# A change to a kernel

A Trainium2 kernel in Tile for eight cores. Each change is traced through the code before it is run; then its result is given, and at the end why.

## The inputs

From the reference program:

~~~python
kernel_name = 'mk_decoder_preln_d1_seqx_r2_2f8133'
~~~

The reference program's inputs, by name, type and shape, before any split over the cores:

~~~text
x: bfloat16 [32, 256, 512]
ctx_1024: bfloat16 [32, 256, 512]
L0_xattn_w_sim: bfloat16 [1536]
L0_xattn_b_sim: bfloat16 [1]
L0_xattn_W_qv: bfloat16 [2048, 512]
L0_xattn_b_qv: bfloat16 [512]
L0_ffn_W_r: bfloat16 [512, 512]
L0_ffn_W_k: bfloat16 [512, 512]
L0_ffn_W_v: bfloat16 [512, 512]
L0_ffn_mu_r: bfloat16 [512]
L0_ffn_mu_k: bfloat16 [512]
~~~

## The kernel

This version passes the check below.

~~~python
import math
import concourse.bass as bass
import concourse.tile as tile
from concourse import mybir
from concourse.libnrt import PhysicalAddress, get_dma_mask_from_physical, logical_to_physical_core_id
BF = mybir.dt.bfloat16
F32 = mybir.dt.float32
ALU = mybir.AluOpType
ACTF = mybir.ActivationFunctionType
AX = mybir.AxisListType
NB = 4
LATE = 7.25
PENALTY = 1.0
P = 128
D = 512
H = 16
HD = 32
SC = 1.0 / math.sqrt(HD)
SHIFT = 45.0
SAFE = 1.015
ALL = ("core_a", "core_b", "hbm")
def input_shard_spec():
    return {"x": (ALL, None, None), "ctx_1024": (ALL, None, None)}
class Tmp:
    def __init__(self, pool, shape, dtype, tag, bufs):
        self.args, self.tag, self.bufs, self.tile = (pool, shape, dtype), tag, bufs, None
        self.users, self.index = [], None
    def get(self):
        if self.tile is None:
            pool, shape, dtype = self.args
            self.tile = pool.tile(shape, dtype, name=self.tag, bufs=self.bufs)
        return self.tile
    def __getitem__(self, k):
        return self.get()[k]
class Plan:
    def __init__(self, start):
        self.ops, self.writer, self.readers, self.start = [], {}, {}, start
    def op(self, eng, us, reads, writes, tiles, fn, other=None, late=0.0):
        n = len(self.ops)
        deps = set()
        for k in list(reads) + list(writes):
            if k in self.writer:
                deps.add(self.writer[k])
        for k in writes:
            deps.update(self.readers.pop(k, ()))
            self.writer[k] = n
        for k in reads:
            self.readers.setdefault(k, []).append(n)
        for t in tiles:
            t.users.append(n)
        deps.discard(n)
        self.ops.append(dict(eng=eng, us=us, deps=deps, tiles=tiles, fn=fn, late=late, ways=[(eng, us, fn)] + ([other] if other else [])))
    def run(self):
        ops = self.ops
        succ = [[] for _ in ops]
        for n, o in enumerate(ops):
            for d in o["deps"]:
                succ[d].append(n)
        path = [0.0] * len(ops)
        for n in reversed(range(len(ops))):
            path[n] = ops[n]["us"] + max([path[m] + 0.19 for m in succ[n]], default=0.0)
        prio = [path[n] - ops[n]["late"] for n in range(len(ops))]
        end = [None] * len(ops)
        missing = [len(o["deps"]) for o in ops]
        ready = [0.0] * len(ops)
        todo = {n for n in range(len(ops)) if not missing[n]}
        free = dict(self.start)
        slots, order = {}, []
        def slot_time(n):
            want = {}
            for x in ops[n]["tiles"]:
                if x.index is None:
                    want[x.tag] = want.get(x.tag, 0) + 1
            t = 0.0
            for tag, k in want.items():
                bufs = max(x.bufs for x in ops[n]["tiles"] if x.tag == tag)
                frees = slots.get(tag)
                if frees is None:
                    frees = slots[tag] = [0.0] * bufs
                done = sorted(f for f in frees if f is not None)
                if len(done) < k:
                    return None
                t = max(t, done[k - 1])
            return t
        while len(order) < len(ops):
            best = None
            for n in todo:
                s = slot_time(n)
                if s is None:
                    continue
                r = max(ready[n], s)
                w = min(ops[n]["ways"], key=lambda w: max(r, free[w[0]]) + w[1] + (PENALTY if w is not ops[n]["ways"][0] else 0.0))
                key = (max(r, free[w[0]]), -prio[n], n)
                if best is None or key < best[0]:
                    best = key, w
            assert best is not None, "tile slots deadlock"
            (t, _, n), way = best
            o = ops[n]
            o["eng"], o["us"], o["fn"] = way
            todo.discard(n)
            end[n] = free[o["eng"]] = t + o["us"]
            for x in o["tiles"]:
                fr = slots[x.tag]
                if x.index is None:
                    x.index = fr.index(min(f for f in fr if f is not None))
                    fr[x.index], x.left, x.last = None, len(x.users), 0.0
                x.left, x.last = x.left - 1, max(x.last, end[n])
                if not x.left:
                    fr[x.index] = x.last + 0.1
            order.append(n)
            for m in succ[n]:
                lag = (0.0 if o["eng"] == "pe" else 0.06) if ops[m]["eng"] == o["eng"] else 0.19
                ready[m] = max(ready[m], end[n] + lag)
                missing[m] -= 1
                if not missing[m]:
                    todo.add(m)
        for n in order:
            ops[n]["fn"]()
        return max(end)
def kernel(tc, ins, outs):
    nc = tc.nc
    x, ctx = ins["x"], ins["ctx_1024"]
    out = outs[0]
    groups = [list(range(8))]
    with (
        tc.tile_pool(name="const", bufs=1) as cp,
        tc.tile_pool(name="work", bufs=2) as wp,
        tc.tile_pool(name="small", bufs=4) as sp,
        tc.tile_pool(name="psM", bufs=8, space=bass.MemoryType.PSUM) as psM,
    ):
        xin = [cp.tile([P, 2, D], BF, name=f"xin{b}") for b in range(NB)]
        cin = [cp.tile([P, 2, D], BF, name=f"cin{b}") for b in range(NB)]
        for b in range(NB):
            nc.sync.dma_start(out=xin[b][:], in_=x[b].rearrange("(i p) d -> p i d", p=P))
        rows = cp.tile([20, P], BF, name="rows")
        nc.scalar.dma_start(out=rows[0:12, :], in_=ins["L0_xattn_w_sim"][:].rearrange("(r p) -> r p", p=P))
        nc.scalar.dma_start(out=rows[12:16, :], in_=ins["L0_ffn_mu_r"][:].rearrange("(r p) -> r p", p=P))
        nc.scalar.dma_start(out=rows[16:20, :], in_=ins["L0_ffn_mu_k"][:].rearrange("(r p) -> r p", p=P))
        bq = cp.tile([1, D], BF, name="bq")
        nc.scalar.dma_start(out=bq[:], in_=ins["L0_xattn_b_qv"][:].rearrange("(r p) -> r p", r=1))
        bs = cp.tile([1, 1], BF, name="bs")
        nc.scalar.dma_start(out=bs[:], in_=ins["L0_xattn_b_sim"][:].rearrange("(r p) -> r p", r=1))
        wnat = {}
        for w in ("k", "r", "v"):
            wnat[w] = wp.tile([P, 4, D], BF, name="x1b", bufs=3)
            nc.sync.dma_start(out=wnat[w][:], in_=ins[f"L0_ffn_W_{w}"].rearrange("(k p) n -> p k n", p=P))
        for b in range(NB):
            nc.sync.dma_start(out=cin[b][:], in_=ctx[b].rearrange("(i p) d -> p i d", p=P))
        wq = cp.tile([P, 16, D], BF, name="wq")
        wqv = ins["L0_xattn_W_qv"].rearrange("(k p) n -> p k n", p=P)
        for s in range(4):
            nc.sync.dma_start(out=wq[:, 4 * s : 4 * s + 4, :], in_=wqv[:, 4 * s : 4 * s + 4, :])
        ident = cp.tile([P, P], BF, name="ident")
        identf = cp.tile([P, P], F32, name="identf")
        nc.vector.memset(ident[:], 1.0)
        nc.gpsimd.affine_select(out=ident[:], in_=ident[:], pattern=[[1, P]], compare_op=ALU.is_equal, fill=0.0, base=0, channel_multiplier=-1)
        nc.vector.tensor_copy(out=identf[:], in_=ident[:])
        nhalf = cp.tile([P, 2], F32, name="nhalf")
        nc.vector.memset(nhalf[:], -0.5)
        onesr = cp.tile([1, P], BF, name="onesr")
        nc.vector.memset(onesr[:], 1.0)
        onec = cp.tile([P, 1], F32, name="onec")
        nc.vector.memset(onec[:], 1.0)
        mT = cp.tile([P, NB, 256], BF, name="mT")
        nc.vector.memset(mT[:], -SHIFT / SC)
        v1 = [cp.tile([P, 2, H, HD + 1], BF, name=f"v1_{b}") for b in range(NB)]
        for b in range(NB):
            nc.vector.memset(v1[b][:, :, :, HD : HD + 1], 1.0)
        selc = cp.tile([P, 32], F32, name="selc")
        nc.vector.tensor_reduce(out=selc[:], in_=ident[:].rearrange("p (j q) -> p q j", j=4), axis=AX.X, op=ALU.add)
        sel = cp.tile([P, 4, P], BF, name="sel")
        nc.vector.tensor_copy(out=sel[:], in_=selc[:, 0:4].unsqueeze(2).to_broadcast([P, 4, P]))
        negmask = cp.tile([P, 2, 256], F32, name="negmask")
        nc.gpsimd.memset(negmask[:], 0.0)
        nc.gpsimd.affine_select(out=negmask[:], in_=negmask[:], pattern=[[128, 2], [-1, 256]], compare_op=ALU.is_ge, fill=-1e30, base=0, channel_multiplier=1)
        cols = cp.tile([P, 20], F32, name="cols")
        colb = cp.tile([P, 20], BF, name="colb")
        pt = psM.tile([P, 4, 256], BF, name="pm")
        nc.tensor.transpose(pt[:, 0, 0:20], rows[:], ident[0:20, 0:20])
        nc.vector.tensor_copy(out=cols[:], in_=pt[:, 0, 0:20])
        nc.vector.tensor_copy(out=colb[:], in_=pt[:, 0, 0:20])
        bqb = cp.tile([P, D], F32, name="bqb")
        pm = psM.tile([P, 512], F32, name="pm")
        nc.tensor.matmul(pm[:], lhsT=onesr[:], rhs=bq[:], start=True, stop=True)
        nc.scalar.copy(out=bqb[:], in_=pm[:])
        def copy(eng, dst, src):
            if eng == "act":
                nc.scalar.copy(out=dst, in_=src)
            else:
                nc.vector.tensor_copy(out=dst, in_=src)
        def transpose8(dst, src, eng=("act", "act"), whole=False):
            pt = psM.tile([P, 4, 256], BF, name="pm")
            for i in range(2):
                for c in range(4):
                    nc.tensor.transpose(pt[:, c, i * P : (i + 1) * P], src(i, c), ident[:])
                if not whole:
                    copy(eng[i], dst[:, :, i * P : (i + 1) * P], pt[:, :, i * P : (i + 1) * P])
            if whole:
                copy(eng[0], dst, pt[:])
        def ln_rstd(var, rs):
            nc.gpsimd.tensor_scalar(out=rs, in0=var, scalar1=1e-5, scalar2=None, op0=ALU.add)
            nc.gpsimd.tensor_tensor(out=rs, in0=rs, in1=nhalf[:, 0 : rs.shape[1]] if len(rs.shape) == 2 else nhalf[:].unsqueeze(1).to_broadcast([P, 2, 2]), op=ALU.pow)
        def ln_apply(src, dst, mv, rs, i):
            nc.vector.tensor_scalar(out=dst, in0=src, scalar1=mv[:, i, 0:1], scalar2=rs[:, i : i + 1], op0=ALU.subtract, op1=ALU.mult)
        def layernorm(src, dst):
            mv = sp.tile([P, 2, 2], F32, name="mv", bufs=6)
            rs = sp.tile([P, 2], F32, name="rs", bufs=6)
            for i in range(2):
                st = sp.tile([P, 6], F32, name="st")
                nc.vector.bn_stats(out=st[:], in_=src[:, i, :])
                nc.vector.bn_aggr(out=mv[:, i, :], in_=st[:])
            ln_rstd(mv[:, :, 1], rs[:])
            for i in range(2):
                ln_apply(src[:, i, :], dst[:, i, :], mv, rs, i)
        xT = [cp.tile([P, 4, 256], BF, name=f"xT{b}") for b in range(NB)]
        mv1 = cp.tile([P, NB, 2, 2], F32, name="mv1")
        rs1 = cp.tile([P, NB, 2], F32, name="rs1")
        for b in range(NB):
            for i in range(2):
                st = sp.tile([P, 6], F32, name="st")
                nc.vector.bn_stats(out=st[:], in_=xin[b][:, i, :])
                nc.vector.bn_aggr(out=mv1[:, b, i, :], in_=st[:])
            if b % 2:
                ln_rstd(mv1[:, b - 1 : b + 1, :, 1], rs1[:, b - 1 : b + 1])
        r2 = cp.tile([P, 2 * NB], F32, name="r2")
        rsf = rs1[:].rearrange("p b i -> p (b i)")
        nc.vector.tensor_tensor(out=r2[:], in0=rsf, in1=rsf, op=ALU.mult)
        nc.vector.tensor_tensor(out=r2[:], in0=r2[:], in1=mv1[:].rearrange("p b i s -> p (b i) s")[:, :, 1], op=ALU.mult)
        nc.vector.tensor_scalar(out=r2[:], in0=r2[:], scalar1=SAFE, scalar2=None, op0=ALU.is_le)
        ch = psM.tile([P, 512], F32, name="pm")
        nc.tensor.matmul(ch[0:1, 0 : 2 * NB], lhsT=onec[:], rhs=r2[:], start=True, stop=True)
        flag = cp.tile([1, 1], mybir.dt.int32, name="flag")
        fsum = cp.tile([1, 1], F32, name="fsum")
        nc.vector.tensor_reduce(out=fsum[:], in_=ch[0:1, 0 : 2 * NB], axis=AX.X, op=ALU.add)
        nc.vector.tensor_copy(out=flag[:], in_=fsum[:])
        nsafe = nc.values_load(flag[0:1, 0:1], engines=[mybir.EngineType.PE, mybir.EngineType.DVE], min_val=0, max_val=2 * NB * P)
        wT = {w: cp.tile([P, 4, D], BF, name=f"wT_{w}") for w in ("k", "r", "v")}
        xn = [wp.tile([P, 2, D], BF, name=("th", "ot")[b // 2]) for b in range(NB)]
        for b in range(NB):
            for i in range(2):
                ln_apply(xin[b][:, i, :], xn[b][:, i, :], mv1[:, b], rs1[:, b], i)
            transpose8(xT[b][:], lambda i, c: xn[b][:, i, c * P : (c + 1) * P], eng=("act", "dve"), whole=False)
        def values(b):
            for i in range(2):
                nc.gpsimd.tensor_copy(out=v1[b][:, i, :, 0:HD], in_=xn[b][:, i, :].rearrange("p (h e) -> p h e", h=H))
        ctxT = [cp.tile([P, 4, 256], BF, name=f"ctxT{b}") for b in range(NB)]
        with tc.If(nsafe < 2 * NB * P):
            for b in range(NB):
                mq = sp.tile([P, 2, 4, 32], F32, name="mq", bufs=1)
                nc.vector.memset(mq[:], 0.0)
                for h in range(H):
                    c, j = h // 4, h % 4
                    ps = psM.tile([P, 2, 256], F32, name="pm")
                    xs = xT[b][32 * j : 32 * j + 32, c, :]
                    for i in range(2):
                        nc.tensor.matmul(ps[:, i, :], lhsT=xs[:, i * P : (i + 1) * P], rhs=xs, start=True, stop=True)
                    sm = wp.tile([P, 2, 256], F32, name="df", bufs=1)
                    nc.vector.tensor_tensor(out=sm[:], in0=ps[:], in1=negmask[:], op=ALU.add)
                    nc.vector.tensor_reduce(out=mq[:, :, j, c], in_=sm[:], axis=AX.X, op=ALU.max)
                for i in range(2):
                    pm = psM.tile([P, 512], F32, name="pm")
                    nc.tensor.transpose(pm[:, 0:128], mq[:, i].rearrange("p a b -> p (a b)"), identf[:])
                    nc.vector.tensor_scalar(out=mT[:, b, i * 128 : (i + 1) * 128], in0=pm[:, 0:128], scalar1=-1.0, scalar2=None, op0=ALU.mult)
        gl = [cp.tile([P, 8, D], BF, name=f"gl{i}") for i in range(4)]
        outv = out.rearrange("(r b) (i p) d -> b i p r d", b=NB, p=P)
        for g in gl:
            nc.sync.dma_start(out=g[:, 1:8, :], in_=x[0, 0:P, :].unsqueeze(1).to_broadcast([P, 7, D]))
        plan = Plan(dict(pe=0.0, act=0.0, dve=0.0, pool=0.0, dma=0.0))
        def bank(shape, dtype):
            return Tmp(psM, shape, dtype, "pm", 8)
        def work(shape, name, bufs=2, dtype=BF):
            return Tmp(wp, shape, dtype, name, bufs)
        def small(shape, name, bufs=4, dtype=F32):
            return Tmp(sp, shape, dtype, name, bufs)
        def setup_ops(b):
            op = lambda *a, **k: plan.op(*a, late=LATE * b, **k)
            op("pool", 1.1, [], [("v1", b)], [], lambda: values(b))
            pt = bank([P, 4, 256], BF)
            def tr():
                for c in range(4):
                    for i in range(2):
                        nc.tensor.transpose(pt[:, c, i * P : (i + 1) * P], cin[b][:, i, c * P : (c + 1) * P], ident[:])
            op("pe", 0.6, [], [("ctx", b)], [pt], tr)
            op("act", 0.9, [("ctx", b)], [("ctxT", b)], [pt], lambda: nc.scalar.copy(out=ctxT[b][:], in_=pt[:]), other=("dve", 0.6, lambda: nc.vector.tensor_copy(out=ctxT[b][:], in_=pt[:])))
        def weight_ops():
            for w in ("k", "r", "v"):
                for hf in range(2):
                    pt = bank([P, 4, 256], BF)
                    def tr(w=w, hf=hf, pt=pt):
                        for c in range(4):
                            for i in range(2):
                                nc.tensor.transpose(pt[:, c, i * P : (i + 1) * P], wnat[w][:, 2 * hf + i, c * P : (c + 1) * P], ident[:])
                    def ev(w=w, hf=hf, pt=pt):
                        nc.scalar.mul(out=wT[w][:, :, hf * 256 : hf * 256 + 256], in_=pt[:], mul=0.5 if w == "v" else 1.0)
                    def ev2(w=w, hf=hf, pt=pt):
                        nc.vector.tensor_scalar(out=wT[w][:, :, hf * 256 : hf * 256 + 256], in0=pt[:], scalar1=0.5 if w == "v" else 1.0, scalar2=None, op0=ALU.mult)
                    plan.op("pe", 0.6, [], [("wt", w, hf)], [pt], tr)
                    plan.op("act", 0.9, [("wt", w, hf)], [("wT", w, hf)], [pt], ev, other=("dve", 0.6, ev2))
        def attention_ops(b):
            op = lambda *a, **k: plan.op(*a, late=LATE * b, **k)
            at = work([P, 2, H, HD], "at", 1)
            for c in range(4):
                ps = [Tmp(psM, [P, 512], F32, "pm", 8) for _ in range(4)]
                pT = [work([P, 3, 128], "pT", 8) for _ in range(4)]
                o, rc = bank([P, 2, 4, HD + 1], F32), small([P, 2, 4], "rc")
                def scores(c=c, ps=ps):
                    xs = [xT[b][32 * j : 32 * j + 32, c, :] for j in range(4)]
                    ms = [mT[32 * j : 32 * j + 4, b, :] for j in range(4)]
                    ss = [sel[32 * j : 32 * j + 4, c, :] for j in range(4)]
                    for lo, hi, k in ((0, 256, 0), (256, 384, 128)):
                        for j in range(4):
                            nc.tensor.matmul(ps[j][:, lo:hi], lhsT=xs[j][:, k : k + 128], rhs=xs[j][:, k:256], start=True, stop=False)
                        for j in range(4):
                            nc.tensor.matmul(ps[j][:, lo:hi], lhsT=ss[j], rhs=ms[j][:, k:256], start=False, stop=True)
                op("pe", 0.55, [], [("ps", b, c)], ps, scores)
                for j in range(4):
                    def ex(p=pT[j], q=ps[j]):
                        nc.scalar.activation(out=p[:].rearrange("p k q -> p (k q)"), in_=q[:, 0:384], func=ACTF.Exp, scale=SC)
                    def mask(p=pT[j]):
                        dg = p[:, 0:3:2, :]
                        nc.gpsimd.affine_select(out=dg, in_=dg, pattern=[[0, 2], [1, 128]], compare_op=ALU.is_ge, fill=0.0, base=0, channel_multiplier=-1)
                    op("act", 0.371, [("ps", b, c)], [("e", b, c, j)], [ps[j], pT[j]], ex)
                    op("pool", 0.351, [("e", b, c, j)], [("pT", b, c, j)], [pT[j]], mask)
                for jp in range(2):
                    def values_mm(c=c, jp=jp, o=o, pT=pT):
                        for j in (2 * jp, 2 * jp + 1):
                            for i, kk, kt in ((0, 0, 0), (1, 1, 0), (1, 2, 1)):
                                nc.tensor.matmul(o[:, i, j, :], lhsT=pT[j][:, kk, :], rhs=v1[b][:, kt, 4 * c + j, :], start=(kt == 0), stop=(i == kt))
                    op("pe", 0.25, [("pT", b, c, 2 * jp), ("pT", b, c, 2 * jp + 1), ("v1", b)], [("o", b, c, jp)], [o] + pT[2 * jp : 2 * jp + 2], values_mm)
                def norm(c=c, o=o, rc=rc):
                    nc.vector.reciprocal(out=rc[:], in_=o[:, :, :, HD])
                    nc.vector.tensor_tensor(out=at[:, :, 4 * c : 4 * c + 4, :], in0=o[:, :, :, 0:HD], in1=rc[:].unsqueeze(3).to_broadcast([P, 2, 4, HD]), op=ALU.mult)
                op("dve", 0.58, [("o", b, c, 0), ("o", b, c, 1)], [("at", b, c)], [o, rc, at], norm)
            op("dve", 0.6, [("at", b, c) for c in range(4)], [("x1", b)], [at], lambda: nc.vector.tensor_tensor(out=xin[b][:], in0=xin[b][:], in1=at[:].rearrange("p i h e -> p i (h e)"), op=ALU.add))
        def norm_ops(op, b, nm, src, dst, key):
            for i in range(2):
                st, mv, rs = small([P, 6], "st"), small([P, 2], "mv", 6), small([P, 1], "rs", 6)
                def stats(i=i, st=st, mv=mv):
                    nc.vector.bn_stats(out=st[:], in_=src[:, i, :])
                    nc.vector.bn_aggr(out=mv[:], in_=st[:])
                def root(mv=mv, rs=rs):
                    ln_rstd(mv[:, 1:2], rs[:])
                def apply(i=i, mv=mv, rs=rs):
                    nc.vector.tensor_scalar(out=dst[:, i, :], in0=src[:, i, :], scalar1=mv[:, 0:1], scalar2=rs[:], op0=ALU.subtract, op1=ALU.mult)
                tmp = [t for t in (src,) if isinstance(t, Tmp)]
                op("dve", 0.8, [key(i)], [(nm, "mv", b, i)], [st, mv] + tmp, stats)
                op("pool", 0.95, [(nm, "mv", b, i)], [(nm, "rs", b, i)], [mv, rs], root)
                op("dve", 0.33, [(nm, "rs", b, i)], [(nm, b, i)], [mv, rs, dst] + tmp, apply)
        def turn_ops(op, b, nm, src, dst, off):
            pt = bank([P, 4, 256], BF)
            for i in range(2):
                def tr(i=i):
                    for c in range(4):
                        nc.tensor.transpose(pt[:, c, i * P : (i + 1) * P], src[:, i, c * P : (c + 1) * P], ident[:])
                def ev(i=i):
                    nc.scalar.copy(out=dst[:, :, off + i * P : off + (i + 1) * P], in_=pt[:, :, i * P : (i + 1) * P])
                op("pe", 0.28, [(nm, b, i)], [(nm, "pt", b, i)], [src, pt], tr)
                def ev2(i=i):
                    nc.vector.tensor_copy(out=dst[:, :, off + i * P : off + (i + 1) * P], in_=pt[:, :, i * P : (i + 1) * P])
                op("act", 0.478, [(nm, "pt", b, i)], [(nm + "T", b, i)], [pt, dst], ev, other=("dve", 0.335, ev2))
        x2s = [work([P, 2, D], "x2") for _ in range(NB)]
        def xattn_ops(b):
            op = lambda *a, **k: plan.op(*a, late=LATE * b, **k)
            x1b = work([P, 2, D], "x1b", 3, F32)
            op("pool", 2.07, [("x1", b)], [("x1b", b)], [x1b], lambda: nc.gpsimd.tensor_tensor(out=x1b[:], in0=xin[b][:], in1=bqb[:].unsqueeze(1).to_broadcast([P, 2, D]), op=ALU.add), other=("dve", 1.15, lambda: nc.vector.tensor_tensor(out=x1b[:], in0=xin[b][:], in1=bqb[:].unsqueeze(1).to_broadcast([P, 2, D]), op=ALU.add)))
            enc, encT = work([P, 2, D], "enc"), work([P, 4, 256], "encT")
            norm_ops(op, b, "enc", xin[b], enc, lambda i: ("x1", b))
            turn_ops(op, b, "enc", enc, encT, 0)
            eT = [("encT", b, 0), ("encT", b, 1)]
            encS = work([P, 4, 256], "encS", 1)
            for c in range(4):
                op("dve", 0.26, eT, [("encS", b, c)], [encT, encS], lambda c=c: nc.vector.tensor_scalar(out=encS[:, c, :], in0=encT[:, c, :], scalar1=cols[:, 8 + c : 9 + c], scalar2=cols[:, 4 + c : 5 + c], op0=ALU.mult, op1=ALU.add))
            ch = bank([P, 512], F32)
            def rowdot():
                for i in range(2):
                    for c in range(4):
                        nc.tensor.matmul(ch[:, i : i + 1], lhsT=encT[:, c, i * P : (i + 1) * P], rhs=colb[:, c : c + 1], start=(c == 0), stop=False)
                    nc.tensor.matmul(ch[:, i : i + 1], lhsT=onesr[:], rhs=bs[:], start=False, stop=True)
            sim = bank([P, 512], F32)
            A, An, AT = work([P, 2, 256], "A", 1), work([P, 2, 256], "An", 1), work([P, 2, 256], "AT", 1)
            mx, nmx, sA, rA, m = [small([P, 2], n) for n in ("mx", "nmx", "sA", "rA", "m")]
            ptA = bank([P, 2, 256], BF)
            for i in range(2):
                def simm(i=i):
                    for c in range(4):
                        nc.tensor.matmul(sim[:, i * 256 : i * 256 + 256], lhsT=encS[:, c, i * P : (i + 1) * P], rhs=ctxT[b][:, c, :], start=(c == 0), stop=(c == 3))
                def rowmax(i=i):
                    nc.vector.reduce_max(out=mx[:, i : i + 1], in_=sim[:, i * 256 : i * 256 + 256], axis=AX.X)
                    nc.vector.tensor_scalar(out=nmx[:, i : i + 1], in0=mx[:, i : i + 1], scalar1=-1.0, scalar2=None, op0=ALU.mult)
                def ex(i=i):
                    nc.scalar.activation(out=A[:, i, :], in_=sim[:, i * 256 : i * 256 + 256], func=ACTF.Exp, bias=nmx[:, i : i + 1], accum_out=sA[:, i : i + 1])
                def scale(i=i):
                    nc.vector.reciprocal(out=rA[:, i : i + 1], in_=sA[:, i : i + 1])
                    nc.vector.tensor_scalar(out=An[:, i, :], in0=A[:, i, :], scalar1=rA[:, i : i + 1], scalar2=None, op0=ALU.mult)
                def tr(i=i):
                    for jt in range(2):
                        nc.tensor.transpose(ptA[:, jt, i * P : (i + 1) * P], An[:, i, jt * P : (jt + 1) * P], ident[:])
                op("pe", 0.56, [("encS", b, c) for c in range(4)] + [("ctxT", b)], [("sim", b, i)], [sim, encS], simm)
                op("dve", 0.53, [("sim", b, i)], [("mx", b, i)], [sim, mx, nmx], rowmax)
                op("act", 0.46, [("mx", b, i)], [("A", b, i)], [sim, nmx, A, sA], ex)
                op("dve", 0.4, [("A", b, i)], [("An", b, i)], [A, sA, rA, An], scale)
                op("pe", 0.16, [("An", b, i)], [("ptA", b, i)], [An, ptA], tr)
            op("dve", 0.33, [("ptA", b, 0), ("ptA", b, 1)], [("AT", b)], [ptA, AT], lambda: nc.vector.tensor_copy(out=AT[:], in_=ptA[:]))
            op("pe", 0.15, eT, [("ch", b)], [ch, encT], rowdot)
            op("dve", 0.08, [("ch", b), ("mx", b, 0), ("mx", b, 1)], [("m", b)], [ch, mx, m], lambda: nc.vector.tensor_tensor(out=m[:], in0=ch[:, 0:2], in1=mx[:], op=ALU.add))
            def row():
                for i in range(2):
                    nc.tensor.matmul(ch[0:1, 8 + i * P : 8 + (i + 1) * P], lhsT=m[:, i : i + 1], rhs=identf[:], start=True, stop=True)
            op("pe", 0.4, [("m", b)], [("ch", b)], [m, ch], row)
            nb, er, es, bt, hc = small([1, 2], "nb"), small([1, 256], "er", 2), small([1, 2], "es"), small([P, 2], "bt", 4, BF), small([P, 4], "hc")
            def topmax():
                nc.vector.reduce_max(out=nb[:, 0:1], in_=ch[0:1, 8:264], axis=AX.X)
                nc.vector.tensor_scalar(out=nb[:, 1:2], in0=nb[:, 0:1], scalar1=-1.0, scalar2=None, op0=ALU.mult)
            op("dve", 0.53, [("ch", b)], [("nb", b)], [ch, nb], topmax)
            op("act", 0.46, [("nb", b)], [("er", b)], [ch, nb, er, es], lambda: nc.scalar.activation(out=er[:], in_=ch[0:1, 8:264], func=ACTF.Exp, bias=nb[:, 1:2], accum_out=es[:, 0:1]))
            op("dve", 0.08, [("er", b)], [("es", b)], [es], lambda: nc.vector.reciprocal(out=es[:, 1:2], in_=es[:, 0:1]))
            def column():
                for i in range(2):
                    nc.tensor.matmul(ch[:, 300 + i : 301 + i], lhsT=er[:, i * P : (i + 1) * P], rhs=es[:, 1:2], start=True, stop=True)
            op("pe", 0.1, [("es", b)], [("ch", b)], [er, es, ch], column)
            op("dve", 0.07, [("ch", b)], [("bt", b)], [ch, bt], lambda: nc.vector.tensor_copy(out=bt[:], in_=ch[:, 300:302]))
            def context():
                for c in range(4):
                    for i in range(2):
                        nc.tensor.matmul(ch[:, 304 + c : 305 + c], lhsT=enc[:, i, c * P : (c + 1) * P], rhs=bt[:, i : i + 1], start=(i == 0), stop=(i == 1))
            op("pe", 0.15, [("bt", b), ("enc", b, 0), ("enc", b, 1)], [("ch", b)], [enc, bt, ch], context)
            op("dve", 0.07, [("ch", b)], [("hc", b)], [ch, hc], lambda: nc.vector.tensor_copy(out=hc[:], in_=ch[:, 304:308]))
            hqT, prod, w1 = work([P, 4, 256], "hqT", 1), work([P, 4, 256], "prod", 1), work([P, 4, D], "w1", 1)
            for c in range(4):
                op("act", 0.52, [("hc", b)], [("w4", b, c)], [hc, w1], lambda c=c: nc.scalar.mul(out=w1[:, c, :], in_=wq[:, 12 + c, :], mul=hc[:, c : c + 1]), other=("dve", 0.33, lambda c=c: nc.vector.tensor_scalar(out=w1[:, c, :], in0=wq[:, 12 + c, :], scalar1=hc[:, c : c + 1], scalar2=None, op0=ALU.mult)))
                op("dve", 0.335, [("w4", b, c)], [("w1", b, c)], [w1], lambda c=c: nc.vector.tensor_tensor(out=w1[:, c, :], in0=w1[:, c, :], in1=wq[:, c, :], op=ALU.add))
            for cc in range(2):
                pq = bank([P, 512], F32)
                sl = slice(2 * cc, 2 * cc + 2)
                def attend(cc=cc, pq=pq):
                    for k in range(2):
                        c = 2 * cc + k
                        for jt in range(2):
                            nc.tensor.matmul(pq[:, k * 256 : k * 256 + 256], lhsT=cin[b][:, jt, c * P : (c + 1) * P], rhs=AT[:, jt, :], start=(jt == 0), stop=(jt == 1))
                op("pe", 0.56, [("AT", b)], [("pq", b, cc)], [pq, AT], attend)
                op("act", 0.478, [("pq", b, cc)], [("hqT", b, cc)], [pq, hqT], lambda pq=pq, sl=sl: nc.scalar.copy(out=hqT[:, sl, :], in_=pq[:].rearrange("p (k t) -> p k t", k=2)), other=("dve", 0.6, lambda pq=pq, sl=sl: nc.vector.tensor_copy(out=hqT[:, sl, :], in_=pq[:].rearrange("p (k t) -> p k t", k=2))))
                op("dve", 0.335, [("hqT", b, cc)], [("prod", b, cc)], [hqT, encT, prod], lambda sl=sl: nc.vector.tensor_tensor(out=prod[:, sl, :], in0=encT[:, sl, :], in1=hqT[:, sl, :], op=ALU.mult))
            for i in range(2):
                pf = bank([P, 512], F32)
                need = ([("hqT", b, 0), ("hqT", b, 1)], [("prod", b, 0), ("prod", b, 1)], eT + [("w1", b, c) for c in range(4)])
                for s, f in enumerate((hqT, prod, encT)):
                    def feats(i=i, s=s, f=f, pf=pf):
                        for c in range(4):
                            w = w1[:, c, :] if s == 2 else wq[:, 4 + 4 * s + c, :]
                            nc.tensor.matmul(pf[:], lhsT=f[:, c, i * P : (i + 1) * P], rhs=w, start=(s == 0 and c == 0), stop=(s == 2 and c == 3))
                    op("pe", 1.07, need[s], [("pf", b, i)], [f, pf] + ([w1] if s == 2 else []), feats)
                op("dve", 0.62, [("pf", b, i), ("x1b", b)], [("x2", b, i)], [pf, x1b, x2s[b]], lambda i=i, pf=pf: nc.vector.tensor_tensor(out=x2s[b][:, i, :], in0=pf[:], in1=x1b[:, i, :], op=ALU.add))
        def ffn_ops(b):
            op = lambda *a, **k: plan.op(*a, late=LATE * b, **k)
            x2 = x2s[b]
            h, hT, df = work([P, 2, D], "h", 1), work([P, 4, 260], "hT", 1), work([P, 4, 256], "df", 1)
            norm_ops(op, b, "h", x2, h, lambda i: ("x2", b, i))
            op("pool", 0.05, [], [("hT0", b)], [hT], lambda: nc.gpsimd.memset(hT[:, :, 0:4], 0.0))
            turn_ops(op, b, "h", h, hT, 4)
            op("dve", 0.61, [("hT0", b), ("hT", b, 0), ("hT", b, 1)], [("df", b)], [hT, df], lambda: nc.vector.tensor_tensor(out=df[:], in0=hT[:, :, 4:260], in1=hT[:, :, 3:259], op=ALU.subtract))
            mk, mr = work([P, 4, 256], "mixk"), work([P, 4, 256], "mixr")
            for c in range(4):
                op("dve", 0.4, [("df", b)], [("mk", b, c)], [df, hT, mk], lambda c=c: nc.vector.scalar_tensor_tensor(out=mk[:, c, :], in0=df[:, c, :], scalar=cols[:, 16 + c : 17 + c], in1=hT[:, c, 3:259], op0=ALU.mult, op1=ALU.add))
            for c in range(4):
                op("act", 0.4, [("df", b)], [("mr", b, c)], [df, mr], lambda c=c: nc.scalar.mul(out=mr[:, c, :], in_=df[:, c, :], mul=cols[:, 12 + c : 13 + c]), other=("dve", 0.2, lambda c=c: nc.vector.tensor_scalar(out=mr[:, c, :], in0=df[:, c, :], scalar1=cols[:, 12 + c : 13 + c], scalar2=None, op0=ALU.mult)))
            op("dve", 0.61, [("mr", b, c) for c in range(4)], [("mr", b)], [mr, hT], lambda: nc.vector.tensor_tensor(out=mr[:], in0=mr[:], in1=hT[:, :, 3:259], op=ALU.add))
            ka, th, ot = work([P, 4, 256], "ka", 1), work([P, 2, D], "th"), work([P, 2, D], "ot")
            for cc in range(2):
                pk = bank([P, 512], F32)
                sl = slice(2 * cc, 2 * cc + 2)
                def keys(cc=cc, pk=pk):
                    for q in range(2):
                        for c in range(4):
                            nc.tensor.matmul(pk[:, q * 256 : q * 256 + 256], lhsT=wT["k"][:, c, (2 * cc + q) * P : (2 * cc + q + 1) * P], rhs=mk[:, c, :], start=(c == 0), stop=(c == 3))
                op("pe", 1.1, [("mk", b, c) for c in range(4)] + [("wT", "k", cc)], [("pk", b, cc)], [pk, mk], keys)
                op("act", 0.478, [("pk", b, cc)], [("kr", b, cc)], [pk, ka], lambda pk=pk, sl=sl: nc.scalar.activation(out=ka[:, sl, :], in_=pk[:].rearrange("p (k t) -> p k t", k=2), func=ACTF.Relu))
                op("dve", 0.335, [("kr", b, cc)], [("ka", b, cc)], [ka], lambda sl=sl: nc.vector.tensor_tensor(out=ka[:, sl, :], in0=ka[:, sl, :], in1=ka[:, sl, :], op=ALU.mult))
            for i in range(2):
                pz = bank([P, 512], F32)
                def gates(i=i, pz=pz):
                    for c in range(4):
                        nc.tensor.matmul(pz[:], lhsT=mr[:, c, i * P : (i + 1) * P], rhs=wT["r"][:, c, :], start=(c == 0), stop=(c == 3))
                op("pe", 1.07, [("mr", b), ("wT", "r", 0), ("wT", "r", 1)], [("pz", b, i)], [pz, mr], gates)
                op("act", 0.478, [("pz", b, i)], [("th", b, i)], [pz, th], lambda i=i, pz=pz: nc.scalar.activation(out=th[:, i, :], in_=pz[:], func=ACTF.Tanh, scale=0.5))
            for i in range(2):
                pv = bank([P, 512], F32)
                def vals(i=i, pv=pv):
                    for c in range(4):
                        nc.tensor.matmul(pv[:], lhsT=ka[:, c, i * P : (i + 1) * P], rhs=wT["v"][:, c, :], start=(c == 0), stop=(c == 3))
                def last(i=i, pv=pv):
                    nc.vector.scalar_tensor_tensor(out=ot[:, i, :], in0=th[:, i, :], scalar=1.0, in1=pv[:], op0=ALU.add, op1=ALU.mult)
                    nc.vector.tensor_tensor(out=ot[:, i, :], in0=ot[:, i, :], in1=x2[:, i, :], op=ALU.add)
                op("pe", 1.07, [("ka", b, 0), ("ka", b, 1), ("wT", "v", 0), ("wT", "v", 1)], [("pv", b, i)], [pv, ka], vals)
                op("dve", 1.06, [("pv", b, i), ("th", b, i)], [("ot", b, i)], [pv, th, x2, ot], last)
            def gather():
                land = gl[2 * (b % 2) : 2 * (b % 2) + 2]
                both = [g[:] for g in land]
                if b < 0:
                    with tc.collective(replica_groups=groups, shared_outs=both, sems=2) as col:
                        for i in range(2):
                            inc = col.remote_dma_broadcast_einops(land[i][:], ot[:, i, :], remote_sem=col.sems[i], repeat="R p f -> S p R f")
                            col.wait_inc(col.sems[i], inc, acquire=[land[i][:]])
                            nc.sync.dma_start(out=outv[b, i], in_=land[i][:])
                    return
                with tc.collective(replica_groups=groups, shared_outs=both, sems=3) as col:
                    passed = col.remote_sem_update_broadcast(col.sems[2]).ins
                    for arm in tc.SwitchCoreId([mybir.EngineType.Pool]):
                        logical, parity = arm.logical, arm.node_id_4
                        r = logical % 8
                        phys = [logical_to_physical_core_id(logical - r + k, parity, trn_type="TRN2") for k in range(8)]
                        masks = [get_dma_mask_from_physical(phys[k], phys[0]) for k in range(8)]
                        if r:
                            pa = PhysicalAddress.from_phys(phys[0], node_id=parity)
                            for i in range(2):
                                col.remote_dma(land[i][:, r, :], ot[:, i, :], remote_sem=col.sems[i], pid=pa.pnc, routing_id=pa.rid, dma_engine_mask=masks[r])
                        else:
                            for i in range(2):
                                col.wait_inc(col.sems[i], sum(bin(m).count("1") for m in masks[1:]), acquire=[land[i][:]])
                    col.wait_inc(col.sems[2], passed.remote_sem_inc(), acquire=both)
                    for i in range(2):
                        nc.sync.dma_start(out=outv[b, i, :, 0], in_=ot[:, i, :])
                        nc.sync.dma_start(out=outv[b, i, :, 1:8], in_=land[i][:, 1:8])
            op("pool", 3.5, [("ot", b, 0), ("ot", b, 1)], [("gather", b)], [ot], gather)
            op("dma", 6.6, [("gather", b)], [("out", b)], [ot], lambda: None)
        weight_ops()
        for b in range(NB):
            setup_ops(b)
            attention_ops(b)
            xattn_ops(b)
            ffn_ops(b)
        with tc.manual_schedule(engines={mybir.EngineType.PE, mybir.EngineType.Activation, mybir.EngineType.DVE, mybir.EngineType.Pool}):
            print("PLAN", plan.run())
~~~

## The check

Each version is built for the chip and then run in the instruction-level simulator with its race detector on. The run must end, and the outputs must be finite and agree with the reference within bounds. A version can fail by a data race, a semaphore race, a deadlock, NaN or inf, wrong values, a read of memory that it has not written, or a refusal by the build. The simulator fills memory that was never written with NaN and refuses most reads of bytes that still belong to an earlier tile. Tile gives a tile its slot at its first write; tiles of one tag take their slots in the order in which the code first writes them, while other ready work may be reordered; a deadlock over slots is found when the kernel is built. The race detector takes semaphore waits and drains, with what follows from them, as order. Queue order serves between TensorE's matmuls and transposes, except in the row-tile case below; on another engine it does not order a compute instruction's write after an earlier compute instruction's read, whatever the distance. It also counts as data races, when nothing orders them, two engines on one PSUM bank and 32-partition quadrant, reads included; two matmuls from different row tiles of one tiling mode into one bank and quadrant; and two Pool instructions in which different Q7 cores both read or both write the same 16 partitions, the cores being counted from each operand's start partition. A wait on an engine's compute instruction covers its earlier compute instructions. Most reads of SBUF or PSUM bytes last written under another tensor's name are refused, padding included.

## Change 1, to the kernel above

~~~diff
--- before.py
+++ after.py
@@ -11,6 +11,7 @@
 NB = 4
 LATE = 7.25
 PENALTY = 1.0
+COLD = 33.0
 P = 128
 D = 512
 H = 16
@@ -97,6 +98,8 @@
             (t, _, n), way = best
             o = ops[n]
             o["eng"], o["us"], o["fn"] = way
+            if o["eng"] == "pe" and t < COLD:
+                o["us"] *= 1.7
             todo.discard(n)
             end[n] = free[o["eng"]] = t + o["us"]
             for x in o["tiles"]:
~~~

### Trace

1. Hunk 1 adds the constant `COLD = 33.0`. Hunk 2, in `Plan.run`, multiplies a chosen PE op's `o["us"]` by 1.7 when it starts before 33. Directly, no tile, shape, bank, semaphore or operand changes. `end`, `free["pe"]`, `ready` and slot times do, so the emission order and the `ways` choices can change.

2. Is the Python sound? `o["eng"], o["us"], o["fn"] = way` runs first, so the scaling applies once per op. `prio` is already computed from unscaled times. `COLD` is a module global. The 33 µs itself never reaches the chip. That closes.

3. Can a reordered plan break data dependencies? An op enters `todo` only when `missing[m]` is zero, and `deps` covers writers and readers per key. Tile also derives the semaphores from accesses. Races and wrong values are therefore not opened by order alone.

4. Can slots deadlock? For tiles of the plan, `slot_time` returns None until an earlier tile's last user has been listed (`if not x.left: fr[x.index] = ...`). That closes for tiles the plan knows. But `slots` starts as `[0.0] * bufs`, and some tags are still held from outside: `wnat[w] = wp.tile([P, 4, D], BF, name="x1b", bufs=3)` holds all three "x1b" slots until `weight_ops` has transposed k, r and v. `xn` holds "th" and "ot" until `values(b)`.

5. "th"/"ot": `values(b)` is ready at 0 on Pool. By hand, v1(0) starts at 0, v1(1) at 1.1, v1(2) near 5.0 and v1(3) near 7.5, long before any `ffn_ops` write of `th` or `ot`. That closes.

6. "x1b": do the weight transposes still come before `x1b`? Priorities from path minus late: weight k about 17.2, r 15.4, v 14.7; scores 37.0, 29.7, 22.5, 15.2 for b=0..3; ctx 30.8, 23.5, 16.3; x1b(0) 23.5. Weight transposes run only in PE gaps where nothing better can start.

7. First trips with the factor: scores(0,0) 0–0.94, scores(0,1) 0.94–1.87 (all 8 banks), ctx(0) to 2.89, ctx(1) to 3.91, scores(0,2) to 4.85, then values of c=0 and c=1 to 6.55, scores(0,3) to 7.48, values of c=2 to 8.33, scores(1,0) to 9.27, scores(1,1) to 10.2, values of c=3 to 11.05, one values op of b=1 to 11.48. No weight transpose fits before then, as PE is practically never idle. The first, k half 0, runs at 11.48–12.5. Unscaled, PE ops are 1.7 times shorter and leave earlier gaps waiting on banks and masks.

8. Middle trip: norm(0,3) ends near 11.8 and x1(0) near 12.5. DVE takes the enc statistics first, so x1b(0) is placed on Pool near 13.0. PE is then in scores(1,2) until 13.43; k half 1 comes only near 16.6. So x1b(0) is emitted before the last reader of any `wnat` tile, with all three slots held.

9. Is that already a cycle? Between the two, PE holds values(1,0), values(1,1), scores(1,3) and scores(2,0). Their masks precede x1b(0) on Pool, so if the build only keeps each engine's order, Pool can stall until k half 1 and proceed. By this estimate step 8 alone need not lock.

10. Later: x1b(1) needs the r tile freed or x1b(0) dead, the latter only after x2(0). Weight r at 15.4 ranks below ctx(2), scores(2) and all the xattn(0) matmuls. x1(1) is due near 22–23. If r follows values of b=2 on PE, those wait on masks queued on Pool behind x1b(1), which waits on r: a closed cycle. The hand times become approximate here, so this is likely but not exact. The `assert best is not None` cannot see it, because the plan thinks three "x1b" slots are free.

11. Remaining places: `gl` buffers alternate by `b % 2`, and every core emits the same plan, so the collectives match. The PSUM tag "pm" has no live tile from before the plan. Both close.

12. Weighing: races, values and operands stay closed. The open fault is the unaccounted "x1b" slots, with x1b placed ahead of the weight transposes under fixed engine order. The forecast is a slot deadlock found at the build; a pass remains possible if the real gaps let weight r through in time.

Verdict before the run: it deadlocks (chance of passing: 38 in 100).

### Result

The version deadlocked.

~~~text
concourse.bass_interp.DeadlockException: Deadlock detected!
Tile x1b_1055 (needed by I-1056, InstTensorTensor from kernel.py::368) is waiting for a slot of tag 'x1b' (without tag= or offset=, a tile's tag is its name) of pool 'work' (bufs=3); all of that tag's slots are held by x1b_126, x1b_128, x1b_130.
If the tiles on a line above must be live at the same time, raise bufs= for their tag or give some of them another tag.
Core 0, ins I-1116, InstTensorScalarPtr from kernel.py::204 deadlocked waiting for instruction I-1056, InstTensorTensor from kernel.py::368 to start in instruction I-1116
Core 0, ins I-1117, InstTensorTensor from kernel.py::205 deadlocked waiting for instruction I-1116, InstTensorScalarPtr from kernel.py::204 to complete in instruction I-1117
Core 0, ins I-1141, InstTensorScalarPtr from kernel.py::204 deadlocked waiting for instruction I-1117, InstTensorTensor from kernel.py::205 to start in instruction I-1141
Core 0, ins I-1141, InstTensorScalarPtr from kernel.py::204 deadlocked waiting for instruction I-1116, InstTensorScalarPtr from kernel.py::204 to start in instruction I-1141
Core 0, ins I-1142, InstTensorTensor from kernel.py::205 deadlocked waiting for instruction I-1141, InstTensorScalarPtr from kernel.py::204 to complete in instruction I-1142
Core 0, ins I-1144, InstTensorScalarPtr from kernel.py::347 deadlocked waiting for instruction I-1117, InstTensorTensor from kernel.py::205 to complete in instruction I-1144
Core 0, ins I-1158, InstTensorScalarAffineSelect from kernel.py::324 deadlocked waiting for instruction I-1142, InstTensorTensor from kernel.py::205 to start in instruction I-1158
Core 0, ins I-1161, InstTensorScalarPtr from kernel.py::347 deadlocked waiting for instruction I-1142, InstTensorTensor from kernel.py::205 to complete in instruction I-1161
Core 0, ins I-1161, InstTensorScalarP
~~~

## Trying a fix

Steps 8 and 10 found it: `x1b_1055` for I-1056, the `x1b` addition, waits while `x1b_126`, `x1b_128` and `x1b_130`, the `wnat` tiles, hold all three slots. The scaled `o["us"]` moved the transposes behind it. A repair must place every `("wt", w, hf)` before any `x1b`, without more SBUF.

~~~diff
--- before.py
+++ after.py
@@ -366,5 +366,6 @@
             op = lambda *a, **k: plan.op(*a, late=LATE * b, **k)
             x1b = work([P, 2, D], "x1b", 3, F32)
-            op("pool", 2.07, [("x1", b)], [("x1b", b)], [x1b], lambda: nc.gpsimd.tensor_tensor(out=x1b[:], in0=xin[b][:], in1=bqb[:].unsqueeze(1).to_broadcast([P, 2, D]), op=ALU.add), other=("dve", 1.15, lambda: nc.vector.tensor_tensor(out=x1b[:], in0=xin[b][:], in1=bqb[:].unsqueeze(1).to_broadcast([P, 2, D]), op=ALU.add)))
+            turned = [("wt", w, hf) for w in ("k", "r", "v") for hf in range(2)]
+            op("pool", 2.07, [("x1", b)] + turned, [("x1b", b)], [x1b], lambda: nc.gpsimd.tensor_tensor(out=x1b[:], in0=xin[b][:], in1=bqb[:].unsqueeze(1).to_broadcast([P, 2, D]), op=ALU.add), other=("dve", 1.15, lambda: nc.vector.tensor_tensor(out=x1b[:], in0=xin[b][:], in1=bqb[:].unsqueeze(1).to_broadcast([P, 2, D]), op=ALU.add)))
             enc, encT = work([P, 2, D], "enc"), work([P, 4, 256], "encT")
             norm_ops(op, b, "enc", xin[b], enc, lambda i: ("x1", b))
~~~

All six transposes, the last readers of the `wnat` tiles, are now emitted before any `x1b` on either engine, so the plan's three free slots are real. `COLD` stays, and SBUF does not grow. The new edges raise the transposes' priority and reorder the plan again. `ot` has a similar unlisted debt to `values(2)` and `values(3)`, but those Pool copies come many microseconds earlier. A pass is expected. Chance of passing: 86 in 100.

The patched version passed the check.

The run confirms that the edge `turned` removes the deadlock with `COLD` kept; the patched version was not run on a chip. It cures the fault but adds more order than needed: the "must" over "every" transpose is false, since one released `wnat` tile serves the first `x1b`. An earlier start of `x1b` is given up. "Steps 8 and 10" is half true: step 10 names x1b(1). "ot" remains to mend.

## Why change 1 failed

The deciding rule, from the message, is that a tile waits for a slot of its tag, while `tc.manual_schedule` keeps the order in which the plan lists an engine's ops. `slot_time` starts every tag with `[0.0] * bufs` and so does not count the `wnat` tiles. Before the change only timing protected these lines: in the plan with unscaled PE times, slots were released in time. No edge of the plan tied an `x1b` write to the weight transposes.

By a recount of the planner, the `enc` transpose of b=0, i=0, which waits behind the `x1b` write, is listed on PE before k half 1, so no `wnat` tile can be released.

On a chip. The build stops while the instructions are being ordered, so no program exists and nothing reaches a chip.

The trace in hindsight. The forecast was right. Steps 4 and 6 decided it: "x1b" held outside the plan, with weight transposes ranked low (k, r, v paths recount to 17.16, 15.35, 14.68; x1b(0) to 23.53). Step 6's figures for scores and ctx are false: they recount to 38.13, 30.88, 23.63, 16.38 and to 31.93, 24.68, 17.43, because the path through A, AT and hqT is longer than the one through m. Step 7's PE times recount, but its last item is false: the place from 11.475 to 12.495 goes to ctx(2), not to k half 0. Step 8's "k half 1 comes only near 16.6" is false too: k half 0 runs there.

Step 9's "step 8 alone need not lock" is false: the first `x1b` locks, because PE reaches the `enc` transpose that waits behind it before k half 1. The trace left that transpose out. Step 10 names the wrong trip: "x1b(1), which waits on r"; the r tile and the k tile were both still held. Step 9's "Their masks precede x1b(0)" rests on hand times; the message shows a mask, I-1158, behind I-1056 but not which. The result settles step 8's Pool placement, and the patched version's pass agrees with the missing order that steps 4 and 8 point at.

To carry over. When a change alters the timing of a planner that fixes engine order, check each slot tag that tiles made outside the plan still hold. For each write of the plan that needs one of those slots, check that the last readers that release it are listed before every op on their engine that waits, directly or through others, behind that write.
